# A change to a kernel

A Trainium2 kernel in raw Bass. Each change is traced through the code before it is run; then its result is given, and at the end why.

## The inputs

From the reference program:

~~~python
kernel_name = 'mk_gnn_ffn_d1_gnn_r8_0ffe34'
~~~

The reference program's inputs, by name, type and shape:

~~~text
x: float32 [6250, 256]
src: int32 [100000]
dst: int32 [100000]
L0_gnn_W: float32 [256, 256]
L0_gnn_att_src: float32 [8, 32]
L0_gnn_att_dst: float32 [8, 32]
L0_gnn_bias: float32 [256]
L0_gnn_ln_scale: float32 [256]
L0_gnn_ln_bias: float32 [256]
L0_ffn_W_gat: float32 [256, 16]
L0_ffn_att_src: float32 [4, 4]
L0_ffn_att_dst: float32 [4, 4]
L0_ffn_b_gat: float32 [16]
L0_ffn_ln_gamma: float32 [16]
L0_ffn_ln_beta: float32 [16]
L0_ffn_W1: float32 [4, 256, 512]
L0_ffn_b1: float32 [4, 512]
L0_ffn_W2: float32 [4, 512, 256]
L0_ffn_b2: float32 [4, 256]
L0_ffn_edge_index: int32 [2, 131072]
~~~

## The kernel

This version passes the check below. Parts that the changes do not touch are left out, as marked.

~~~python
import concourse.bass as bass
from concourse import mybir
from contextlib import ExitStack
N = 6250
T = 49
NP = T * 128
D = 256
BLK = 128
CH = 4
NSL = 4
CG = 8
HB = 512
HW = 576
SPREAD = 16.0
PRE2 = 24
# ... lines 16 to 26 left out
def build(nc, x_d, src_d, dst_d, W_d, as_d, ad_d, bias_d, lns_d, lnb_d, Wg_d, gas_d, gad_d, bg_d, gam_d, bet_d,
          W1_d, b1_d, W2_d, b2_d, ei_d, out_d):
    f32, i32, u32, i16, u16, f16, b16 = (mybir.dt.float32, mybir.dt.int32, mybir.dt.uint32, mybir.dt.int16, mybir.dt.uint16,
# ... lines 30 to 32 left out
    X = mybir.AxisListType.X
    ctx = ExitStack()
    with ctx:
        def sb(name, shape, dt=f32):
            return ctx.enter_context(nc.sbuf_tensor(name, shape, dt))
# ... lines 38 to 41 left out
        def sems(names):
            return [sem(n) for n in names.split()]
        flags = sb("flags", [1, 16], i32)
        g1, g2 = Graph(), Graph()
        g1.n, g1.E, g1.J, g1.H, g1.C = 1, 100000, 782, 8, 32
        g2.n, g2.E, g2.J, g2.H, g2.C = 2, 131072, 1024, 4, 4
        for q in (g1, g2):
# ... lines 49 to 53 left out
            q.K = -(-q.NCH // BLK)
            q.table = nc.dram_tensor(f"table{q.n}", (NP, q.R), f32).ap()
            q.asrc = nc.dram_tensor(f"asrc{q.n}", (NP, q.H), f32).ap()
            q.tm_d = nc.dram_tensor(f"tm{q.n}", (2 * q.K * 128,), i16).ap()
# ... lines 58 to 64 stand in the diff
        J1, K1, NC1 = g1.J, g1.K, g1.NCH
        J2, K2, NC2, W2 = g2.J, g2.K, g2.NCH, g2.W
        NG1 = NC1 // CG
        SECT = list(range(52, NC2 // W2, 2)) + [NC2 // W2]
        NSEC = len(SECT) - 1
        idx1f = sb("idx1", [128, 1664])
        g1.idx = idx1f[:, 0:NC1].bitcast(u32)
        g2.idx = sb("idx2", [128, NC2], u32)
# ... lines 73 to 79 stand in the diff
        acc1 = big[:, :].rearrange("p (t r) -> p t r", r=g1.R)
        acc2f = sb("acc2", [128, (T + 1) * g2.AR])
        acc2 = acc2f[:, :].rearrange("p (t r) -> p t r", r=g2.AR)
# ... lines 83 to 95 left out
        b2B = sb("b2B", [128, 4, D])
        b1c = sb("b1c", [128, 4, 4])
        iota = sb("iota", [128, 128])
        ident = sb("ident", [128, 128])
        ident16 = sb("ident16", [128, 128], b16)
        tri = sb("tri", [128, 128])
        ones = sb("ones", [128, 128])
        pidx = sb("pidx", [128, 9])
        rmask = sb("rmask", [128, 1])
        epsc = sb("epsc", [128, 1])
        iota16 = sb("iota16", [128, NC2], f16)
# ... lines 107 to 125 left out
        Sall = sb("Sall", [128, 3072])
# ... lines 127 to 129 left out
        STb = sb("STb", [128, 1024])
# ... lines 131 to 140 left out
        ad2 = big[:, T * g1.R:T * g1.R + 128].rearrange("p (c h) -> p c h", h=8)
# ... lines 142 to 145 left out
        pbank = [pb(f"pb{i}", [128, 512]) for i in range(8)]
# ... lines 147 to 165 left out
        Z16 = x_f[:, 6656:6752].bitcast(f16)[:, 0:177]
        selq = x_f[:, 6752:6784].bitcast(f16)[:, 0:T]
        sel2 = x_f[:, 6784:6784 + T]
        tri16 = x_f[:, 6848:6912].bitcast(f16)
# ... lines 170 to 175 left out
        Av = [x_f[:, 128 * n:128 * n + 64].bitcast(f16) for n in range(NB)]
        Ad = [x_f[:, 128 * n + 64:128 * n + 128].bitcast(f16) for n in range(NB)]
        Bv = [x_f[:, 512 + 288 * n:800 + 288 * n].bitcast(b16) for n in range(NB)]
        dcd = [x_f[:, 1664 + HW * n:1664 + HW * n + HW] for n in range(6)]
        W1s = early[:, 0:2048].rearrange("p (w k f) -> p w k f", w=2, k=2)
# ... lines 181 to 196 stand in the diff
        s_c, s_v, s_stage, s_cnt, p_tot, s_pair, p_flag, s_flag, s_fold = sems(
            "s_c s_v s_stage s_cnt p_tot s_pair p_flag s_flag s_fold")
        a_rs, s_mv, s_nb, a_xn, p_tr, v_xT, a_xT, p_ft, a_hc, v_tw = sems("a_rs s_mv s_nb a_xn p_tr v_xT a_xT p_ft a_hc v_tw")
        s_pk, p_pk, s_map, p_map, s_ready, s_tab = sems("s_pk p_pk s_map p_map s_ready s_tab")
        l_fu, l_su, l_ru, l_tmu, l_tmlu, s_fu, s_pu, s_tu = sems("l_fu l_su l_ru l_tmu l_tmlu s_fu s_pu s_tu")
        l_ta, l_tg = sems("l_ta1 l_ta2"), sems("l_tg1 l_tg2")
        xs = {n: sem("x_" + n) for n in ("v", "p", "z", "m", "go_p", "end_p")}
        l_g = sems("l_g0 l_g1")
        l_d1, s_dlT, v_oT, p_tp, a_w32, p_ad, v_z, a_ex, v_msg, p_sum, v_add = sems(
            "l_d1 s_dlT v_oT p_tp a_w32 p_ad v_z a_ex v_msg p_sum v_add")
        l_dr = sems("l_dr0 l_dr1")
        s_bF, v_mk, p_mk, s_dg, p_tot2, s_tm2, s_tails, s_base, p_ps, v_pk = sems(
            "s_bF v_mk p_mk s_dg p_tot2 s_tm2 s_tails s_base p_ps v_pk")
        s_lane, v_bv, a_av, p_pl, s_idx2 = sems("s_lane v_bv a_av p_pl s_idx2")
# ... lines 211 to 221 stand in the diff
        DONE2 = SECT[0] * W2
        def sort_order():
            yield 2000, [("keys",)]
# ... lines 225 to 243 left out
        for cost, step in sort_order():
# ... lines 245 to 249 left out
        for step, t in zip(sort_steps, due):
# ... lines 251 to 254 left out
        def ffn_order():
# ... lines 256 to 266 left out
            for bi in range(len(blk)):
                turns = ([up(bi + 1)] if bi + 1 < len(blk) else []) + [down(bi)]
                while turns:
                    for one in list(turns):
                        step = next(one, None)
                        if step is None:
                            turns.remove(one)
                        else:
                            yield step
                if blk[bi][1] == 12 and blk[bi][0] + 2 < 4:
                    yield [("weights", blk[bi][0] + 2)]
        ffn_steps = list(ffn_order())
        NFILL2 = 4 * CH * (SECT[0] + 2)
        taken = [PRE2 + n * PACE // 1000 for n in range(NFILL2 + 1)]
        LATE = min(taken[-1], len(ffn_steps))
        def ffn_at(n):
            return [op for s in ffn_steps[taken[n]:taken[n + 1]] for op in s]
        downs = {}
        for bi, (_, gi) in enumerate(blk):
# ... lines 286 to 299 stand in the diff
                for k in range(q.K):
# ... lines 301 to 307 stand in the diff
                s = ei % 2
                if ei >= 2:
                    sp.wait_ge(p_up, 4 * 13 * (ei - 1))
                else:
                    sp.wait_ge(s_tab, 2)
                    sp.wait_ge(a_hc, 2 * T)
                    sp.wait_ge(p_ft, 2 * T)
                    sp.wait_ge(l_h[0], 16 * 49)
                    sp.wait_ge(l_h[1], 16 * 49)
                sp.dma_start(W1s[:, s, :, :], W1_d[ei].rearrange("(k p) f -> p k f", p=128)).then_inc(l_w1[s], 16)
                if ei >= 2:
                    sp.wait_ge(p_dn, last_down[13 * (ei - 1) - 1] + 1)
                sp.dma_start(W2s[:, s, :, :], W2_d[ei].rearrange("(f p) d -> p f d", p=128)).then_inc(l_w1[s], 16)
            if op[0] == "down":
                _, bi, j = op
                n = downs[(bi, j)]
# ... lines 324 to 333 stand in the diff
                sp.dma_start(buf[0:127, :], ap[o:o + 127 * J1].rearrange("(p j) -> p j", j=J1)).then_inc(l_e1, 16)
                n = g1.E - 127 * J1 - o
                sp.dma_start(buf[127:128, 0:n], ap[o + 127 * J1:g1.E].rearrange("(p j) -> p j", p=1)).then_inc(l_e1, 16)
            for k in range(4):
                sp.dma_start(x_sb[:, 12 * k:12 * k + 12, :], xv[:, 12 * k:12 * k + 12, :]).then_inc(l_x, 16)
            sp.wait_ge(s_stage, 4)
            sp.dma_start(x_sb[0:N - 48 * 128, 48, :], x_d[48 * 128:N, :]).then_inc(l_x, 16)
            slow = dict(allow_slow_non_contiguous=True)
            sp.dma_start(Wt, W_d.rearrange("(k p) n -> p k n", p=128), **slow).then_inc(l_w, 16)
            sp.dma_start(Wx1[:, :, 0:D], W_d.rearrange("(k p) n -> p k n", p=128), **slow).then_inc(l_w, 16)
            sp.dma_start(Wx2[:, :, 0:16], Wg_d.rearrange("(k p) n -> p k n", p=128), **slow).then_inc(l_w, 16)
            for dst, srcap in ((attB[:, 0, :], as_d), (attB[:, 1, :], ad_d), (gatB[:, 0, :], gas_d), (gatB[:, 1, :], gad_d)):
                sp.dma_start(dst, srcap.rearrange("h c -> (h c)").partition_broadcast(128), **slow).then_inc(l_w, 16)
            for dst, srcap in ((biasB, bias_d), (lnsB, lns_d), (lnbB, lnb_d), (gB[:, 0, :], bg_d), (gB[:, 1, :], gam_d),
                               (gB[:, 2, :], bet_d)):
                sp.dma_start(dst, srcap.partition_broadcast(128), **slow).then_inc(l_w, 16)
# ... lines 350 to 385 left out
            for i in range(NG1):
                if i >= 2:
                    sp.wait_ge(v_oT, i - 1)
                sp.dma_start(DR[:, i % 2, :], dlT_d[CG * i:CG * i + CG, :].rearrange("c n -> (c n)").partition_broadcast(128)).then_inc(
                    l_dr[i % 2], 16)
                if i == MAPAT:
                    sp_tile_map(sp, g2, s_tm2, 1, l_tm2, l_tml2)
            sp.wait_ge(s_idx2, 2)
            for k in range(4):
# ... lines 395 to 400 stand in the diff
                sp.dma_start(g2.table[128 * i:128 * i + 128, :], hrow[:, m % 2, 0:g2.R]).then_inc(l_h[m % 2], 16)
# ... lines 402 to 419 stand in the diff
                if n < 24:
                    sp.wait_ge(v_out, 8 * n + 8)
                    sp.dma_start(out_d[n * 256:n * 256 + 256, :].rearrange("(t p) d -> p t d", p=128),
                                 x_sb[:, 2 * n:2 * n + 2, :]).then_inc(l_o, 16)
                else:
                    sp.wait_ge(v_out, 196)
                    sp.dma_start(out_d[48 * 128:N, :], x_sb[0:N - 48 * 128, 48, :]).then_inc(l_o, 16)
                if n + NY < 25:
                    yload(n + NY)
            sp.wait_ge(l_o, 16 * 25)
        def sp_true_peaks(sp, q, flagged, ready):
            reg = sp.alloc_register(f"sp_peak{q.n}")
            sp.wait_ge(s_flag, flagged)
            sp.load([reg], flags[0:1, q.n:q.n + 1])
            with sp.If_ne(reg, 0):
# ... lines 435 to 437 left out
        def g_true_peaks(g, q, flagged, ready):
            reg = g.alloc_register(f"g_peak{q.n}")
            rows = (big if q.n == 1 else early)[:, 0:q.NCH * q.H].rearrange("p (c h) -> p c h", h=q.H)
            g.wait_ge(s_flag, flagged)
            g.load([reg], flags[0:1, q.n:q.n + 1])
            with g.If_ne(reg, 0):
                g.wait_ge(s_ready, ready)
                g.wait_ge(l_ta[q.n - 1], 16)
                for c in range(q.NCH):
                    g.indirect_dma_start(out=rows[:, c, :], out_offset=None, in_=q.asrc,
                                         in_offset=bass.IndirectOffsetOnAxis(ap=q.idx[:, c:c + 1], axis=0)).then_inc(
                        l_tg[q.n - 1], 16)
            g.free_register(reg)
        def g_edges2(g, m, lo, hi, base):
            for i in range(lo, hi):
                s, r = i % 3, i - base
                if r >= 3:
                    g.wait_ge(m["v_ms"], 6 * (r - 2))
                for k in range(W2):
                    c = i * W2 + k
                    g.indirect_dma_start(out=Gt2[s][:, k, :], out_offset=None, in_=g2.table,
                                         in_offset=bass.IndirectOffsetOnAxis(ap=g2.idx[:, c:c + 1], axis=0)).then_inc(m["l_g"][s], 16)
        def pool_program(g):
            imp = dict(allow_small_or_imprecise_dtypes=True)
            g.iota(iota[:, :], [[1, 128]], base=0, channel_multiplier=0, **imp).then_inc(s_c, 1)
            g.iota(pidx[:, :], [[128, 9]], base=0, channel_multiplier=1, **imp).then_inc(s_c, 1)
            g.iota(iota16[:, :], [[1, NC2]], base=0, channel_multiplier=0, **imp).then_inc(s_c, 1)
# ... lines 465 to 474 left out
            for k in range(K1):
                for rb, rd in ((R1S, rowS_d), (R1D, rowD_d)):
                    g.indirect_dma_start(out=rb[:, k, :], out_offset=None, in_=rd,
                                         in_offset=bass.IndirectOffsetOnAxis(ap=pairu[:, k:k + 1], axis=0)).then_inc(l_blk, 16)
# ... lines 479 to 494 left out
            for i in range(NG1):
                for k in range(CG):
# ... lines 497 to 499 left out
                    g.indirect_dma_start(out=G1[:, i % 2, k, :], out_offset=None, in_=g1.table,
                                         in_offset=bass.IndirectOffsetOnAxis(ap=g1.idx[:, c:c + 1], axis=0)).then_inc(l_g[i % 2], 16)
            g_true_peaks(g, g2, 3, 2)
            g.wait_ge(s_tab, 2)
# ... lines 504 to 508 left out
            for n in range(NSEC):
                g.wait_ge(s_tails, NSEC)
                g.load([reg], flags[0:1, 4 + n:5 + n])
                with g.If_ne(reg, 0):
                    g.wait_ge(main2["v_ad"], DONE2)
                    g_edges2(g, tail2, SECT[n], SECT[n + 1], SECT[0])
            g.free_register(reg)
        def a_features(a, q, i, m, rs, nb):
            if i < T:
                if m >= 2:
                    a.wait_ge(p_tr, m - 1)
                a.activation(xn[:, i % 2, :], x_sb[:, i, :], ACT.Identity, scale=rs[:, i:i + 1], bias=nb[:, i:i + 1]).then_inc(a_xn, 1)
# ... lines 521 to 525 left out
            if 0 <= i - 2 < T:
# ... lines 527 to 530 left out
                a.copy(hrow[:, m2 % 2, 0:q.R], pbank[2 + m2 % 2][:, 0:q.R]).then_inc(a_hc, 1)
        def a_sort(a, op):
            if op[0] == "onehots":
# ... lines 534 to 539 left out
                a.activation(Ad[n], iota16[:, 0:128], ACT.Abs, scale=-1.0, bias=laneF[:, j:j + 1]).then_inc(a_av, 1)
                a.wait_ge(a_av, 2 * j + 1)
                a.activation(Av[n], Ad[n], ACT.Relu, scale=nuF[:, j:j + 1], bias=uF[:, j:j + 1]).then_inc(a_av, 1)
        def a_ffn(a, op):
            if op[0] == "up" and op[3] == 1:
                _, bi, f, _ = op
                ei, gi = blk[bi]
                n, nt, b = 4 * bi + f, groups[gi][1], 5 + (4 * bi + f) % 2
                a.wait_ge(p_up, n + 1)
                if bi >= 2:
# ... lines 550 to 575 stand in the diff
            a.activation(rs1[:, 0:T], mv1[:, 0:T, 1], ACT.Sqrt, bias=epsc[:, :]).then_inc(a_rs, 1)
            a.wait_ge(s_nb, 1)
            for i in range(T + 2):
                a_features(a, g1, i, i, rs1, nb1)
            for i in range(NG1 + 1):
                if i >= 1:
                    e = i - 1
                    a.wait_ge(v_z, 4 * e + 4)
                    a.activation(G1[:, e % 2, :, 256:264], z1b[:, e % 2, :, :], ACT.Exp).then_inc(a_ex, 1)
                if i < NG1:
                    a.wait_ge(p_tp, i + 1)
                    if i >= 2:
                        a.wait_ge(p_sum, CG * (i - 1))
                    a.copy(S1[:, i % 2, :, :].rearrange("p c n -> p (c n)"), pbank[0][:, :].bitcast(b16)).then_inc(a_w32, 1)
# ... lines 590 to 595 stand in the diff
                    if i >= 2:
                        a.wait_ge(v_f, 5 * (i - 2) + 3)
                    a.activation(xn[:, i % 2, :], x_sb[:, i, :], ACT.Identity, scale=rs1[:, i:i + 1],
# ... lines 599 to 604 left out
            for i in range(T + BT + 3):
# ... lines 606 to 608 left out
                if 0 <= i - 1 < T and ((i - 1) % BT == BT - 1 or i == T):
                    g = (i - 1) // BT
                    lo = g * BT
                    a.wait_ge(s_mv, 3 + g)
                    a.activation(rs3[:, lo:i], mv3[:, lo:i, 1], ACT.Sqrt, bias=epsc[:, :]).then_inc(a_rs, 1)
# ... lines 614 to 618 left out
            a.wait_ge(s_self, 1)
            a.activation(acc2[:, 0:T, 16:20], small4[:, :].rearrange("p (t h) -> p t h", h=4), ACT.Exp).then_inc(a_self, 1)
            a.wait_ge(s_start2, 1)
# ... lines 622 to 635 stand in the diff
                if n == LATE_SQRT:
                    a.wait_ge(s_sc, 1)
                    a.activation(late_ct, late_ct, ACT.Sqrt, scale=1.0 / 16, bias=epsc[:, :]).then_inc(a_sc, 1)
# ... lines 639 to 641 left out
                for step in ffn_steps[at:at + 2]:
                    for op in step:
                        a_ffn(a, op)
                at += 2
            for step in ffn_steps[at:]:
                for op in step:
                    a_ffn(a, op)
        BT = 7
# ... lines 650 to 655 left out
        gate = late2[:, 1176:1372].rearrange("p (t c) -> p t c", t=T)
        late_m1, late_ct = late2[:, 1372:1421], late2[:, 1421:1470]
        def fin_order():
            for i in range(T + 2):
                rows = [[("n", i), ("b", i), ("u", i)] if i < T else [], [("e", i - 1), ("s", i - 1)] if 0 <= i - 1 < T else [],
# ... lines 661 to 699 left out
        def p_peaks(pe, q, n):
            H = q.H
# ... lines 702 to 705 left out
        def peak_views(q):
            H = q.H
# ... lines 708 to 710 left out
        def p_true_peaks(pe, q, flagged, ready):
            H = q.H
            xd, xr, rows, Z, ZH = peak_views(q)
# ... lines 714 to 716 left out
            with pe.If_ne(reg, 0):
                pe.wait_ge(s_ready, ready)
                with pe.Fori(0, q.NCH) as i:
                    pe.wait_ge(xs["v"], 5)
                    for h in range(H):
                        pe.transpose(pbank[h // 4][:, 128 * (h % 4):128 * (h % 4) + 128], ZH[:, h, :], ident[:, :]).then_inc(xs["p"], 1)
# ... lines 723 to 757 left out
        def p_ffn(pe, op):
            if op[0] == "up":
                _, bi, f, k = op
                ei, gi = blk[bi]
                t0, nt = groups[gi]
                n, w, b = 4 * bi + f, ei % 2, 5 + (4 * bi + f) % 2
                if k == 0:
                    if f == 0 and gi == 0:
                        pe.wait_ge(l_w1[w], 32 * (ei // 2 + 1))
                    if n >= 2:
                        pe.wait_ge(a_gel, n - 1)
                t = pe.matmul(pbank[b][:, 0:nt * 128], W1s[:, w, k, f * 128:f * 128 + 128],
                              xT[:, t0:t0 + nt, k * 128:k * 128 + 128], start=k == 0, stop=k == 1)
                if k == 1:
                    t.then_inc(p_up, 1)
            if op[0] == "down":
                _, bi, j = op
                ei, gi = blk[bi]
                n, w = downs[(bi, j)], ei % 2
                b = (4, 7)[n % 2]
                if n >= 2:
                    pe.wait_ge(v_y, n - 1)
                for f in range(4):
                    if j == 0:
# ... lines 782 to 833 stand in the diff
            pe.matmul(pbank[0][:, 0:T], ones[:, :], cnt[:, :], start=True, stop=True).then_inc(p_tot, 1)
            pe.matmul(pbank[1][:, 0:T], tri[:, :], cnt[:, :], start=True, stop=True).then_inc(p_tot, 1)
            pe.matmul(pbank[2][:, 0:1], ones[:, :], small[:, 0:1], start=True, stop=True).then_inc(p_flag, 1)
# ... lines 837 to 840 left out
            for n, (b, w) in enumerate(((5, 0), (6, 1))):
                z3 = (tmp(4, f32, 896) if w == 0 else tmp(3, f32, 896)).rearrange("p (k n) -> p k n", n=128)
                for h, k0 in enumerate((0, 4)):
                    kn = min(4, K1 - k0)
                    pe.wait_ge(s_map, 1 if n == 0 and h == 0 else 1 + 2 * n + h)
                    for k in range(kn):
                        t = pe.transpose(pbank[b][:, k * 128:k * 128 + 128], z3[:, k0 + k, :], ident[:, :])
# ... lines 848 to 850 left out
            regs = [pe.alloc_register(f"per_{k}") for k in range(CG)]
            for i in range(NG1 + 1):
                if i < NG1:
                    if i == 0:
                        pe.wait_ge(s_tab, 1)
# ... lines 856 to 858 left out
                    if i >= 1:
                        pe.wait_ge(v_z, 4 * (i - 1) + 1)
# ... lines 861 to 863 left out
                    t.then_inc(p_ad, 1)
                    if i >= 1:
                        pe.wait_ge(a_w32, i)
                    for k in range(CG):
                        t = pe.transpose(pbank[0][:, :].bitcast(b16)[:, k * 128:k * 128 + 128], ST1[:, i % 2, k, :], ident16[:, :])
                    t.then_inc(p_tp, 1)
                for k in range(CG):
# ... lines 871 to 877 left out
                        pe.matmul(sbank[c % 3][:, 0:g1.R], S1[:, (i - 1) % 2, k, :], G1[:, (i - 1) % 2, k, :],
                                  start=True, stop=True).then_inc(p_sum, 1)
                    for op in sort_at(i * CG + k):
# ... lines 881 to 886 stand in the diff
                p_features(pe, g2, Wx2, i, T + i)
# ... lines 888 to 906 stand in the diff
                    p_ffn(pe, op)
        def vector_program(v):
# ... lines 909 to 929 left out
            def tile_counts(q, made):
# ... lines 931 to 934 left out
                if q.n == 2:
                    v.tensor_scalar(t128[:, 0:q.K], pidx[:, 0:q.K], q.cum[:, T - 1:T], -float(T), ALU.is_ge, ALU.mult).then_inc(*c.one())
                    v.wait_ge(*c.now())
                    v.tensor_tensor(tcn[:, 0:q.K], tcn[:, 0:q.K], t128[:, 0:q.K], ALU.add).then_inc(*c.one())
                    v.wait_ge(*c.now())
                v.tensor_scalar(tci[:, 0, 0:q.K], tcn[:, 0:q.K], float(q.AR), None, ALU.mult).then_inc(*c.one())
                v.wait_ge(*c.now())
                v.tensor_scalar(tci[:, 1, 0:q.K], tcn[:, 0:q.K], float(2 * q.H), None, ALU.mult).then_inc(made, 1)
# ... lines 943 to 945 left out
            v.memset(x_sb[:, T - 1, :], 0.0).then_inc(s_stage, 1)
# ... lines 947 to 952 left out
            for b in range(T):
                v.tensor_scalar(sc1, bF1, float(b), 0.0, ALU.is_equal, ALU.add, accum_out=cnt[:, b:b + 1]).then_inc(*c.one())
# ... lines 955 to 1054 left out
            for n, (b, w) in enumerate(((5, 0), (6, 1))):
                for h, k0 in enumerate((0, 4)):
                    kn = min(4, K1 - k0)
# ... lines 1058 to 1069 left out
            regs = [v.alloc_register(f"dvr_{k}") for k in range(2 * CG)]
# ... lines 1071 to 1088 left out
            def rows(i):
                s = i % 2
                v.wait_ge(l_dr[s], 16 * (i // 2 + 1))
                if i >= 2:
                    v.wait_ge(p_tp, i - 1)
                v.tensor_scalar(ST1[:, s, :, :].rearrange("p c n -> p (c n)"), DR[:, s, :], pidx[:, 0:1], None,
                                ALU.is_equal).then_inc(v_oT, 1)
# ... lines 1096 to 1172 left out
            for i in range(T + BT + 3):
                rows = []
# ... lines 1175 to 1319 left out
            v.tensor_reduce(m1, sc4, X, ALU.max).then_inc(*c.one())
# ... lines 1321 to 1345 left out
            v.tensor_reduce(ct, r1, X, ALU.add).then_inc(*c.one())
# ... lines 1347 to 1351 left out
            v.tensor_tensor(gate, r1, col(ct, 4), ALU.mult).then_inc(*c.one())
            for step in ffn_steps[at[0]:]:
                for op in step:
                    v_ffn(v, op)
            v.wait_ge(*c.now())
            for n in range(25):
                s = n % NY
                v.wait_ge(l_yr[s], 16 * (n // NY + 1))
                for j in range(1 if n == 24 else 2):
                    ti = 2 * n + j
# ... lines 1362 to 1368 stand in the diff
            v.reciprocal(rs[:, lo:hi], rs[:, lo:hi]).then_inc(*c.one())
            v.wait_ge(*c.now())
            v.scalar_tensor_tensor(nb[:, lo:hi], mv[:, lo:hi, 0], -1.0, rs[:, lo:hi], ALU.mult, ALU.mult).then_inc(s_nb, 1)
        def v_unsorted(v, c, shift7, prefix, padded_chunks, offsets, tile_counts):
            reg = v.alloc_register("v_flag0")
            v.wait_ge(s_flag, 1)
            v.load([reg], flags[0:1, 0:1])
            kept, c.sem, c.n = (c.sem, c.n), s_xv, 0
            with v.If_ne(reg, 0):
# ... lines 1378 to 1390 left out
                for b in range(T):
                    v.tensor_scalar(masku, bF1, float(b), None, ALU.is_equal).then_inc(*c.one())
# ... lines 1393 to 1412 left out
        def shift_table(v, c, q, n):
            H = q.H
            tabv = q.tab[:, 0:T * 2 * H].rearrange("p (t w) -> p t w", t=T)
            v.wait_ge(*c.now())
            v.tensor_reduce(small[:, 0:H], asall[:, :, 0:H].rearrange("p t h -> p h t"), X, ALU.max).then_inc(*c.one())
            v.tensor_reduce(small[:, H:2 * H], asall[:, :, 0:H].rearrange("p t h -> p h t"), X, ALU.min).then_inc(*c.one())
# ... lines 1419 to 1421 left out
            v.tensor_reduce(small[0:2 * H, 16:17], pbank[4][0:2 * H, 0:128], X, ALU.max).then_inc(*c.one())
            v.wait_ge(*c.now())
            v.tensor_scalar(small[0:2 * H, 0:2 * H], ident[0:2 * H, 0:2 * H], small[0:2 * H, 16:17], None, ALU.mult).then_inc(s_pk, 1)
# ... lines 1425 to 1435 left out
        def finish_shift(v, c, q):
            H = q.H
# ... lines 1438 to 1455 left out
        def v_true_peaks(v, q, own):
            H = q.H
            xd, xr, rows, Z, ZH = peak_views(q)
# ... lines 1459 to 1500 left out
        def v_sort(v, c, op, tile_counts):
# ... lines 1502 to 1647 left out
            if op[0] == "onehots":
# ... lines 1649 to 1651 left out
                v.tensor_scalar(Bv[j % NB], iota16[:, 0:HW], winF[:, j:j + 1], bE[:, j:j + 1], ALU.is_equal, ALU.mult).then_inc(v_bv, 1)
            if op[0] == "decode":
                w, step = op[1], op[2]
                R, E, M, L, A, Q = (t.bitcast(i32) for t in dcd)
# ... lines 1656 to 1677 left out
                if step == 2:
# ... lines 1679 to 1684 left out
                    v.tensor_scalar(Af, E, 0.0, 512.0, ALU.is_equal, ALU.mult).then_inc(*c.one())
# ... lines 1686 to 1689 left out
                if step == 3:
                    if w == 0:
                        o = slice(0, HW)
                    else:
                        reg = v.alloc_register("v_half")
                        v.load([reg], flags[0:1, 15:16])
                        o = bass.ds(v.snap(reg, min_val=0, max_val=NC2 - HW), HW)
                        v.free_register(reg)
# ... lines 1698 to 1700 left out
                    v.tensor_copy(g2.dl[:, o], Lf).then_inc(*c.one())
                    v.tensor_copy(g2.dl16[:, o], Lf).then_inc(s_idx2, 1)
                    v.wait_ge(*c.now())
                    v.wait_ge(s_idx2, w + 1)
                    if w == 1:
                        v.sem_inc(s_ready, 1)
        def v_ffn(v, op):
            if op[0] == "down":
# ... lines 1709 to 1734 stand in the diff
                    v.wait_ge(m["a_ex"], r - 1)
                v.tensor_tensor(z, G[:, :, 16:20], ad2[:, :, 0:4], ALU.add).then_inc(m["v_z"], 1)
                v.wait_ge(m["v_z"], 4 * r + 2)
                v.scalar_tensor_tensor(z, z, 0.2, z, ALU.mult, ALU.max).then_inc(m["v_z"], 1)
                v.wait_ge(m["v_z"], 4 * r + 3)
                v.tensor_tensor(z, z, ad2[:, :, 4:8], ALU.subtract).then_inc(m["v_z"], 1)
            def messages(i):
                r, G = i - base, Gt2[i % 3]
                hv = G[:, :, 0:16].rearrange("p c (h k) -> p c h k", k=4)
                parts = [Mb[i % 2][:, :, w, :] for w in range(3)]
                v.wait_ge(m["a_ex"], r + 1)
                v.tensor_tensor(hv, hv, G[:, :, 16:20].unsqueeze(3).broadcast_to([128, W2, 4, 4]), ALU.mult).then_inc(m["v_ms"], 1)
                v.wait_ge(m["v_ms"], 6 * r + 1)
                if r >= 2:
                    v.wait_ge(m["p_sm"], W2 * (r - 1))
                v.tensor_copy(parts[0], G).then_inc(m["v_ms"], 1)
                v.wait_ge(m["v_ms"], 6 * r + 2)
                v.tensor_tensor(G, G, parts[0], ALU.subtract).then_inc(m["v_ms"], 1)
                v.wait_ge(m["v_ms"], 6 * r + 3)
                v.tensor_copy(parts[1], G).then_inc(m["v_ms"], 1)
                v.wait_ge(m["v_ms"], 6 * r + 4)
                v.tensor_tensor(G, G, parts[1], ALU.subtract).then_inc(m["v_ms"], 1)
                v.wait_ge(m["v_ms"], 6 * r + 5)
                v.tensor_copy(parts[2], G).then_inc(m["v_ms"], 1)
            def whole(n):
                v.wait_ge(m["p_sm"], 8 * (n - 2 * base) + 8)
                v.tensor_reduce(sums2[n % 2], pbank[2 + n % 2][:, 0:480].rearrange("p (c w r) -> p c r w", w=3, r=20), X,
                                ALU.add).then_inc(m["v_wh"], 1)
            def add(c):
                rc = c - base * W2
                rg = 4 * (c // CH % 2)
                if c % CH == 0:
                    v.load(regs[rg:rg + 4], g2.tm[0:1, c:c + CH])
                if rc % 8 == 0:
                    v.wait_ge(m["v_wh"], rc // 8 + 1)
                if rc:
                    v.wait_ge(m["v_ad"], rc)
                o = acc2f[:, bass.ds(v.snap(regs[rg + c % CH], min_val=0, max_val=T * g2.AR), 20)]
# ... lines 1773 to 1787 stand in the diff
                            if n % 8 == 0:
                                whole(n // 8 - 1)
                            add(n - 8)
                        if fill:
                            for op in ffn_at(nf):
                                v_ffn(v, op)
                            nf += 1
            whole(hi * 2 - 1)
            for n in range(hi * W2 - 8, hi * W2):
                add(n)
            for r in regs:
                v.free_register(r)
# ... lines 1800 to 1802 left out
        def _(e):
            sync_program(e)
        @block.scalar
        def _(e):
            scalar_program(e)
        @block.vector
        def _(e):
            vector_program(e)
        @block.tensor
        def _(e):
            tensor_program(e)
        @block.gpsimd
        def _(e):
# ... lines 1816 to 1834 left out
~~~

## The check

Each version is built for the chip and then run in the instruction-level simulator with its race detector on. The run must end, and the outputs must be finite and agree with the reference within bounds. A version can fail by a data race, a semaphore race, a deadlock, NaN or inf, wrong values, a read of memory that it has not written, or a refusal by the build. The simulator fills memory that was never written with NaN and refuses most reads of bytes that still belong to an earlier tile.

## Change 1, to the kernel above

~~~diff
--- before.py
+++ after.py
@@ -58,7 +58,8 @@
             q.dl = sb(f"dl{q.n}", [128, q.NCH])
             q.dl16 = sb(f"dlh{q.n}", [128, q.NCH], f16) if q.n == 2 else None
             q.tab = sb(f"tab{q.n}", [128, (T + 1) * 2 * q.H])
-            q.tm = sb(f"tmr{q.n}", [1, 2 * q.K * 128], i16)
+            q.tmf = sb(f"tmr{q.n}", [128, 2 * q.K * 128], i16)
+            q.tm = q.tmf[0:1, :]
             q.cum = sb(f"cum{q.n}", [128, q.n * T])
             q.flagrow = sb(f"fr{q.n}", [1, 8])
             q.peak = sb(f"peak{q.n}", [128, 2 * q.H])
@@ -73,7 +74,7 @@
         slots1 = nc.dram_tensor("slots1", (NC1 * BLK, 2), i32).ap()
         rowS_d = nc.dram_tensor("rowS", (J1, BLK), i32).ap()
         rowD_d = nc.dram_tensor("rowD", (J1, BLK), i32).ap()
-        Y_d = nc.dram_tensor("Y", (NP, 4, D), f32).ap()
+        Y_d = nc.dram_tensor("Y", (25, 4, 128, 2 * D), f32).ap()
         big = sb("big", [128, (T + 1) * g1.R])
         x_f = sb("x_sb", [128, T * D])
         x_sb = x_f[:, :].rearrange("p (t d) -> p t d", d=D)
@@ -181,16 +182,22 @@
         W2s = early[:, 2048:4096].rearrange("p (w f d) -> p w f d", w=2, f=4)
         Gt2 = [z.rearrange("p (c r) -> p c r", r=20) for z in (g1.dl[:, 0:320], g1.dl[:, 320:640], g1.tab[:, 0:320])]
         Mb = [z.bitcast(b16).rearrange("p (c w r) -> p c w r", w=3, c=W2) for z in (g1.tab[:, 320:800], early[:, 4096:4576])]
-        S2 = Sall[:, :].bitcast(b16).rearrange("p (s c n) -> p s c n", s=3, c=W2)
-        ST2 = STb[:, 0:512].bitcast(b16).rearrange("p (s c n) -> p s c n", s=2, c=CH)
+        S2 = Sall[:, 0:2048].bitcast(b16).rearrange("p (s c n) -> p s c n", s=2, c=W2)
+        DR2 = Sall[:, 2048:3072].bitcast(f16).rearrange("p (s n) -> p s n", s=2)
+        ST2 = STb[:, :].bitcast(b16).rearrange("p (s c n) -> p s c n", s=2, c=8)
+        dlT2 = STb[:, 448:1024].bitcast(f16).rearrange("p (k n) -> p k n", n=128)
+        dlT2_d = nc.dram_tensor("dlT2", (K2 * 128, 128), f16).ap()
         tab3f = g2.dl[:, 0:600].bitcast(b16)
+        tabw = g2.dl[:, 600:984].bitcast(b16).rearrange("p (s n) -> p s n", s=2)
         z2 = [z.rearrange("p s c h -> p (s c h)")[:, 0:64].rearrange("p (c h) -> p c h", h=4) for z in (zb, zc)]
         hh = Gb[:, :, :, :].rearrange("p s c r -> p (s c r)")[:, 0:4096].rearrange("p (s f n) -> p s f n", s=2, f=4)
-        Yb = idx1f[:, 0:1536].rearrange("p (s t d) -> p s t d", s=3, t=2)
+        Yb = [z.rearrange("p (t d) -> p t d", t=2)
+              for z in (idx1f[:, 0:512], idx1f[:, 512:1024], idx1f[:, 1024:1536], g1.tmf[:, 0:1024].bitcast(f32))]
+        NYB = len(Yb)
         groups = [(4 * i, 4) for i in range(12)] + [(48, 1)]
         blk = [(ei, gi) for ei in range(4) for gi in range(13)]
         NY = 6
-        Yr = big[:, 0:NY * 2048].rearrange("p (s t e d) -> p s t e d", s=NY, t=2, e=4)
+        Yr = big[:, 0:NY * 2048].rearrange("p (s e t d) -> p s e t d", s=NY, e=4, t=2)
         l_e1, l_e2, l_x, l_w, l_row, l_blk, l_tm1, l_tml1, l_tm2, l_tml2 = sems(
             "l_e1 l_e2 l_x l_w l_row l_blk l_tm1 l_tml1 l_tm2 l_tml2")
         l_h = sems("l_h0 l_h1")
@@ -211,11 +218,13 @@
         l_x2 = sems("l_x2_0 l_x2_1 l_x2_2 l_x2_3 l_x2_4")
         s_xz, a_x1, v_f, a_eu, v_st, a_ln, v_l, s_raw = sems("s_xz a_x1 v_f a_eu v_st a_ln v_l s_raw")
         s_self, a_self, s_start2 = sems("s_self a_self s_start2")
-        names2 = "v_oh p_tp a_st p_ad v_z a_ex v_ms p_sm v_wh v_ad"
+        names2 = "v_st v_oh a_tw p_ad v_z a_ex v_ms p_sm v_wh v_ad"
         main2 = dict(zip(names2.split(), sems(" ".join(n + "2" for n in names2.split()))))
         tail2 = dict(zip(names2.split(), sems(" ".join(n + "z" for n in names2.split()))))
         main2["l_g"], tail2["l_g"] = sems("l_gg0 l_gg1 l_gg2"), sems("l_gz0 l_gz1 l_gz2")
-        l_w1, l_y = sems("l_w10 l_w11"), sems("l_y0 l_y1 l_y2")
+        main2["l_dr"], tail2["l_dr"] = sems("l_dq0 l_dq1"), sems("l_dz0 l_dz1")
+        p_d2, a_d2, l_d2 = sems("p_d2 a_d2 l_d2")
+        l_w1, l_y = sems("l_w10 l_w11"), sems("l_y0 l_y1 l_y2 l_y3")
         p_up, a_gel, p_dn, v_y = sems("p_up a_gel p_dn v_y")
         s_sc, a_sc, v_out, l_o = sems("s_sc a_sc v_out l_o")
         l_yr = sems("l_yr0 l_yr1 l_yr2 l_yr3 l_yr4 l_yr5")
@@ -286,14 +295,14 @@
             for j in range(groups[gi][1]):
                 downs[(bi, j)] = len(downs)
         last_down = {bi: downs[(bi, groups[gi][1] - 1)] for bi, (_, gi) in enumerate(blk)}
-        stores, slot_of, slot_uses = {}, {}, [0, 0, 0]
+        stores, slot_of = {}, {}
         ny = 0
         for (bi, j), n in downs.items():
             slot_of[n] = ny
             if j % 2 or groups[blk[bi][1]][1] == 1:
-                stores[n] = (ny % 3, 16 * (ny // 3 + 1))
+                stores[n] = ny % NYB
                 ny += 1
-        y_end = [16 * len([1 for s, _ in stores.values() if s == k]) for k in range(3)]
+        y_end = [16 * len([1 for s in stores.values() if s == k]) for k in range(NYB)]
         def sp_tile_map(sp, q, made, value, lt, ll):
             sp.wait_ge(made, value)
             for w in range(2):
@@ -301,7 +310,7 @@
                     sp.dma_start(q.tm_d[(w * q.K + k) * 128:(w * q.K + k + 1) * 128].rearrange("(p o) -> p o", o=1),
                                  tci[:, w, k:k + 1]).then_inc(lt, 16)
             sp.wait_ge(lt, 16 * 2 * q.K)
-            sp.dma_start(q.tm[:, :], q.tm_d.rearrange("(a n) -> a n", a=1)).then_inc(ll, 16)
+            sp.dma_start(q.tm, q.tm_d.rearrange("(a n) -> a n", a=1)).then_inc(ll, 16)
         def sp_ffn(sp, op):
             if op[0] == "weights":
                 ei = op[1]
@@ -324,10 +333,28 @@
                 if n in stores:
                     ei, gi = blk[bi]
                     t0, nt = groups[gi]
-                    ti, k, sl = t0 + j, (1 if nt == 1 else 2), stores[n][0]
+                    ti, k, sl = t0 + j, (1 if nt == 1 else 2), stores[n]
                     sp.wait_ge(v_y, n + 1)
-                    sp.dma_start(Y_d[(ti - k + 1) * 128:(ti + 1) * 128, ei, :].rearrange("(t p) d -> p t d", p=128),
-                                 Yb[:, sl, 0:k, :]).then_inc(l_y[sl], 16)
+                    sp.dma_start(Y_d[ti // 2, ei, :, 0:k * D], Yb[sl][:, 0:k, :].rearrange("p t d -> p (t d)")).then_inc(l_y[sl], 16)
+        def sp_rows2(sp, m, n, base):
+            r = n - 2 * base
+            if r >= 2:
+                sp.wait_ge(m["v_st"], r - 1)
+            sp.dma_start(DR2[:, n % 2, :], dlT2_d[8 * n:8 * n + 8, :].rearrange("c n -> (c n)").partition_broadcast(128)).then_inc(
+                m["l_dr"][n % 2], 16)
+        def sp_edges2(sp, m, lo, hi, base, fill):
+            nf = 0
+            sp_rows2(sp, m, 2 * lo, base)
+            sp_rows2(sp, m, 2 * lo + 1, base)
+            for i in range(lo, hi + 2):
+                for u in range(4):
+                    if u in (1, 2) and i + 1 < hi:
+                        sp_rows2(sp, m, 2 * i + 1 + u, base)
+                    for k in range(CH):
+                        if fill:
+                            for op in ffn_at(nf):
+                                sp_ffn(sp, op)
+                            nf += 1
         def sync_program(sp):
             sp.wait_ge(s_stage, 3)
             for buf, ap, o in ((src1, src_d, 0), (dst1, dst_d, 0), (nxt1, dst_d, 1)):
@@ -395,6 +422,8 @@
                 sp.dma_start(x_sb[:, 12 * k:12 * k + 12, :], xv[:, 12 * k:12 * k + 12, :]).then_inc(l_x2[k], 16)
             sp.wait_ge(s_xz, 1)
             sp.dma_start(x_sb[0:N - 48 * 128, 48, :], x_d[48 * 128:N, :]).then_inc(l_x2[4], 16)
+            sp.wait_ge(a_d2, 3)
+            sp.dma_start(dlT2_d.rearrange("(k p) n -> p k n", p=128), dlT2).then_inc(l_d2, 16)
             for i in range(T):
                 m = T + i
                 sp.wait_ge(a_hc, m + 1)
@@ -402,18 +431,31 @@
             sp_true_peaks(sp, g2, 3, 1 + 1)
             sp_ffn(sp, ("weights", 0))
             sp_ffn(sp, ("weights", 1))
-            for step in ffn_steps:
+            sp.wait_ge(l_d2, 16)
+            for step in ffn_steps[0:PRE2]:
+                for op in step:
+                    sp_ffn(sp, op)
+            sp_edges2(sp, main2, 0, SECT[0], 0, True)
+            reg = sp.alloc_register("sp_tail")
+            for n in range(NSEC):
+                sp.wait_ge(s_tails, NSEC)
+                sp.load([reg], flags[0:1, 4 + n:5 + n])
+                with sp.If_ne(reg, 0):
+                    sp.wait_ge(main2["v_ad"], DONE2)
+                    sp_edges2(sp, tail2, SECT[n], SECT[n + 1], SECT[0], False)
+            sp.free_register(reg)
+            for step in ffn_steps[LATE:]:
                 for op in step:
                     sp_ffn(sp, op)
             sp.wait_ge(p_dn, len(downs))
-            for k in range(3):
+            for k in range(NYB):
                 sp.wait_ge(l_y[k], y_end[k])
             def yload(n):
                 s, k = n % NY, (1 if n == 24 else 2)
                 if n >= NY:
                     sp.wait_ge(v_out, 8 * (n - NY) + 8)
-                sp.dma_start(Yr[:, s, 0:k, :, :].rearrange("p t e d -> p t (e d)"),
-                             Y_d[256 * n:256 * n + 128 * k, :, :].rearrange("(t p) e d -> p t (e d)", p=128)).then_inc(l_yr[s], 16)
+                sp.dma_start(Yr[:, s, :, 0:k, :].rearrange("p e t d -> p e (t d)"),
+                             Y_d[n, :, :, 0:k * D].rearrange("e p c -> p e c")).then_inc(l_yr[s], 16)
             for n in range(NY):
                 yload(n)
             for n in range(25):
@@ -550,26 +592,36 @@
                     a.wait_ge(p_dn, last_down[bi - 2] + 1)
                 a.activation(hh[:, bi % 2, f, 0:nt * 128], pbank[b][:, 0:nt * 128], ACT.Gelu,
                              bias=b1c[:, ei, f:f + 1]).then_inc(a_gel, 1)
-        def a_edges2(a, m, lo, hi, base, fill):
+        def a_edges2(a, m, lo, hi, base, fill, tag):
+            regs = [a.alloc_register(f"acr{tag}_{k}") for k in range(W2)]
             nf = 0
+            def tables(i, u):
+                r = i - base
+                if u == 0:
+                    a.load(regs, g2.tm[0:1, i * W2:i * W2 + W2])
+                    if r >= 2:
+                        a.wait_ge(m["p_ad"], 4 * (r - 2) + 4)
+                for k in range(u * CH, u * CH + CH):
+                    t = a.copy(tabw[:, i % 2, 24 * k:24 * k + 24],
+                               tab3f[:, bass.ds(a.snap(regs[k], min_val=0, max_val=T * 24), 24)])
+                t.then_inc(m["a_tw"], 1)
+            for u in range(4):
+                tables(lo, u)
             for i in range(lo, hi + 2):
                 for u in range(4):
-                    if i < hi:
-                        n = 4 * (i - base) + u
-                        a.wait_ge(m["p_tp"], n + 1)
-                        if n >= 2:
-                            a.wait_ge(m["p_ad"], n - 1)
-                        a.copy(ST2[:, n % 2, :, :].rearrange("p c n -> p (c n)"),
-                               pbank[0][:, :].bitcast(b16)[:, 0:CH * 128]).then_inc(m["a_st"], 1)
                     if u == 0 and lo <= i - 1 < hi:
                         r = i - 1 - base
                         a.wait_ge(m["v_z"], 4 * r + 4)
                         a.activation(Gt2[(i - 1) % 3][:, :, 16:20], z2[(i - 1) % 2], ACT.Exp).then_inc(m["a_ex"], 1)
+                    if i + 1 < hi:
+                        tables(i + 1, u)
                     for k in range(CH):
                         if fill:
                             for op in ffn_at(nf):
                                 a_ffn(a, op)
                             nf += 1
+            for r in regs:
+                a.free_register(r)
         def scalar_program(a):
             a.wait_ge(s_c, 9)
             a.wait_ge(s_mv, 1)
@@ -590,6 +642,9 @@
                 for k in range(CG):
                     for op in sort_at(i * CG + k):
                         a_sort(a, op)
+            for h, kn in enumerate((4, 4, 1)):
+                a.wait_ge(p_d2, h + 1)
+                a.copy(dlT2[:, 4 * h:4 * h + kn, :].rearrange("p k n -> p (k n)"), pbank[5 + h][:, 0:128 * kn]).then_inc(a_d2, 1)
             for i in range(T + 2):
                 if i < T:
                     a.wait_ge(l_x2[i // 12], 16)
@@ -622,14 +677,16 @@
             for step in ffn_steps[0:PRE2]:
                 for op in step:
                     a_ffn(a, op)
-            a_edges2(a, main2, 0, SECT[0], 0, True)
+            a.wait_ge(s_tab, 2)
+            a.wait_ge(l_tml2, 16)
+            a_edges2(a, main2, 0, SECT[0], 0, True, "b")
             reg = a.alloc_register("a_tail")
             for n in range(NSEC):
                 a.wait_ge(s_tails, NSEC)
                 a.load([reg], flags[0:1, 4 + n:5 + n])
                 with a.If_ne(reg, 0):
                     a.wait_ge(main2["v_ad"], DONE2)
-                    a_edges2(a, tail2, SECT[n], SECT[n + 1], SECT[0], False)
+                    a_edges2(a, tail2, SECT[n], SECT[n + 1], SECT[0], False, f"z{n}")
             a.free_register(reg)
             at = LATE
             for n in range(1, LATE_OPS + 1):
@@ -782,52 +839,40 @@
                         pe.wait_ge(a_gel, 4 * bi + f + 1)
                     t = pe.matmul(pbank[b][:, 0:D], hh[:, bi % 2, f, j * 128:j * 128 + 128], W2s[:, w, f, :], start=f == 0, stop=f == 3)
                 t.then_inc(p_dn, 1)
-        def p_edges2(pe, m, lo, hi, base, fill, tag):
-            regs = [pe.alloc_register(f"per{tag}_{k}") for k in range(4)]
+        def p_edges2(pe, m, lo, hi, base, fill):
             nf = 0
-            def adst(n):
+            def lookups(n):
                 i, u = divmod(n, 4)
                 r = i - base
-                pe.load(regs, g2.tm[0:1, n * CH:n * CH + CH])
-                pe.wait_ge(m["a_st"], n - 4 * base + 1)
-                if r >= 1:
-                    pe.wait_ge(m["v_z"], 4 * (r - 1) + 1)
-                for k in range(CH):
-                    o = (u * CH + k) * 24
-                    t = pe.matmul(pbank[1][:, o:o + 24], ST2[:, n % 2, k, :],
-                                  tab3f[:, bass.ds(pe.snap(regs[k], min_val=0, max_val=T * 24), 24)], start=True, stop=True)
+                pe.wait_ge(m["a_tw"], n - 4 * base + 1)
+                pe.wait_ge(m["v_st"], 2 * r + u // 2 + 1)
+                if r >= 2:
+                    pe.wait_ge(m["v_z"], 4 * (r - 2) + 1)
+                for k in range(u * CH, u * CH + CH):
+                    t = pe.matmul(pbank[i % 2][:, 24 * k:24 * k + 24], ST2[:, k // 8, k % 8, :], tabw[:, i % 2, 24 * k:24 * k + 24],
+                                  start=True, stop=True)
                 t.then_inc(m["p_ad"], 1)
             for i in range(lo, hi + 2):
                 for u in range(4):
-                    if i < hi:
-                        n = 4 * (i - base) + u
-                        pe.wait_ge(m["v_oh"], n + 1)
-                        if n >= 1:
-                            pe.wait_ge(m["a_st"], n)
-                        for k in range(CH):
-                            t = pe.transpose(pbank[0][:, :].bitcast(b16)[:, k * 128:k * 128 + 128], S2[:, i % 3, u * CH + k, :],
-                                             ident16[:, :])
-                        t.then_inc(m["p_tp"], 1)
-                    if u == 0 and lo <= i - 1 < hi:
-                        adst(4 * i - 1)
-                    if u and i < hi:
-                        adst(4 * i + u - 1)
                     for k in range(CH):
                         c = (i - 2) * W2 + u * CH + k
                         if c >= lo * W2:
                             rc = c - base * W2
                             if u == 0 and k == 0:
                                 pe.wait_ge(m["v_ms"], 6 * (i - 2 - base) + 6)
+                            if k == 0:
+                                pe.wait_ge(m["v_oh"], 4 * (i - 2 - base) + u + 1)
                             if rc >= 16 and rc % 8 == 0:
                                 pe.wait_ge(m["v_wh"], rc // 8 - 1)
-                            pe.matmul(pbank[2 + c // 8 % 2][:, c % 8 * 60:c % 8 * 60 + 60], S2[:, (i - 2) % 3, u * CH + k, :],
+                            pe.matmul(pbank[2 + c // 8 % 2][:, c % 8 * 60:c % 8 * 60 + 60], S2[:, i % 2, u * CH + k, :],
                                       Mb[i % 2][:, u * CH + k, :, :], start=True, stop=True).then_inc(m["p_sm"], 1)
+                        if k == 2 and u >= 2 and i < hi:
+                            lookups(4 * i + 2 * u - 4)
+                            lookups(4 * i + 2 * u - 3)
                         if fill:
                             for op in ffn_at(nf):
                                 p_ffn(pe, op)
                             nf += 1
-            for r in regs:
-                pe.free_register(r)
         def tensor_program(pe):
             pe.wait_ge(s_c, 9)
             pe.wait_ge(s_cnt, 1)
@@ -881,6 +926,12 @@
                         p_sort(pe, op)
             for r in regs:
                 pe.free_register(r)
+            pe.wait_ge(s_idx2, 2)
+            for k in range(K2):
+                n = min(128, NC2 - 128 * k)
+                t = pe.transpose(pbank[5 + k // 4][0:n, 128 * (k % 4):128 * (k % 4) + 128], g2.dl[:, 128 * k:128 * k + n], ident[:, :])
+                if k % 4 == 3 or k == K2 - 1:
+                    t.then_inc(p_d2, 1)
             for i in range(T + 1):
                 if i == 0:
                     pe.wait_ge(v_add, NC1)
@@ -888,19 +939,18 @@
             p_peaks(pe, g2, 1)
             p_true_peaks(pe, g2, 3, 2)
             pe.wait_ge(s_tab, 2)
-            pe.wait_ge(l_tml2, 16)
             pe.wait_ge(s_start2, 1)
             for step in ffn_steps[0:PRE2]:
                 for op in step:
                     p_ffn(pe, op)
-            p_edges2(pe, main2, 0, SECT[0], 0, True, "b")
+            p_edges2(pe, main2, 0, SECT[0], 0, True)
             reg = pe.alloc_register("p_tail")
             for n in range(NSEC):
                 pe.wait_ge(s_tails, NSEC)
                 pe.load([reg], flags[0:1, 4 + n:5 + n])
                 with pe.If_ne(reg, 0):
                     pe.wait_ge(main2["v_ad"], DONE2)
-                    p_edges2(pe, tail2, SECT[n], SECT[n + 1], SECT[0], False, f"z{n}")
+                    p_edges2(pe, tail2, SECT[n], SECT[n + 1], SECT[0], False)
             pe.free_register(reg)
             for step in ffn_steps[LATE:]:
                 for op in step:
@@ -1362,7 +1412,7 @@
                     for ei in range(4):
                         if ei:
                             v.wait_ge(v_out, 4 * ti + ei)
-                        v.scalar_tensor_tensor(x_sb[:, ti, :], Yr[:, s, j, ei, :], gate[:, ti, ei:ei + 1], x_sb[:, ti, :],
+                        v.scalar_tensor_tensor(x_sb[:, ti, :], Yr[:, s, ei, j, :], gate[:, ti, ei:ei + 1], x_sb[:, ti, :],
                                                ALU.mult, ALU.add).then_inc(v_out, 1)
         def rstd(v, c, mv, rs, nb, lo, hi, n):
             v.wait_ge(a_rs, n)
@@ -1709,26 +1759,33 @@
                 _, bi, j = op
                 ei = blk[bi][0]
                 n = downs[(bi, j)]
-                sl = slot_of[n] % 3
+                sl = slot_of[n] % NYB
                 v.wait_ge(p_dn, n + 1)
-                if slot_of[n] >= 3:
-                    v.wait_ge(l_y[sl], 16 * (slot_of[n] // 3))
-                v.tensor_tensor(Yb[:, sl, j % 2, :], pbank[(4, 7)[n % 2]][:, 0:D], b2B[:, ei, :], ALU.add).then_inc(v_y, 1)
+                if slot_of[n] >= NYB:
+                    v.wait_ge(l_y[sl], 16 * (slot_of[n] // NYB))
+                v.tensor_tensor(Yb[sl][:, j % 2, :], pbank[(4, 7)[n % 2]][:, 0:D], b2B[:, ei, :], ALU.add).then_inc(v_y, 1)
         def v_edges2(v, m, lo, hi, base, fill, tag):
             regs = [v.alloc_register(f"dvr{tag}_{k}") for k in range(8)]
             nf = 0
             def onehot(n):
                 i, u = divmod(n, 4)
                 r = n - 4 * base
-                if r >= 12:
-                    v.wait_ge(m["p_sm"], (r - 12) * CH + CH)
-                v.tensor_tensor(S2[:, i % 3, u * CH:u * CH + CH, :], iota16[:, 0:128].unsqueeze(1).broadcast_to([128, CH, 128]),
+                if r >= 8:
+                    v.wait_ge(m["p_sm"], (r - 8) * CH + CH)
+                v.tensor_tensor(S2[:, i % 2, u * CH:u * CH + CH, :], iota16[:, 0:128].unsqueeze(1).broadcast_to([128, CH, 128]),
                                 g2.dl16[:, n * CH:n * CH + CH].unsqueeze(2).broadcast_to([128, CH, 128]),
                                 ALU.is_equal).then_inc(m["v_oh"], 1)
+            def rows(i, h):
+                r = 2 * (i - base) + h
+                v.wait_ge(m["l_dr"][h], 16 * (i - base + 1))
+                if r >= 2:
+                    v.wait_ge(m["p_ad"], 2 * (r - 2) + 2)
+                v.tensor_scalar(ST2[:, h, :, :].rearrange("p c n -> p (c n)"), DR2[:, h, :], pidx[:, 0:1], None,
+                                ALU.is_equal).then_inc(m["v_st"], 1)
             def score(i):
                 r, G, z = i - base, Gt2[i % 3], z2[i % 2]
                 v.wait_ge(m["p_ad"], 4 * r + 4)
-                v.tensor_reduce(ad2, pbank[1][:, 0:W2 * 24].rearrange("p (c w h) -> p c h w", w=3, h=8), X, ALU.add).then_inc(m["v_z"], 1)
+                v.tensor_reduce(ad2, pbank[i % 2][:, 0:W2 * 24].rearrange("p (c w h) -> p c h w", w=3, h=8), X, ALU.add).then_inc(m["v_z"], 1)
                 v.wait_ge(m["v_z"], 4 * r + 1)
                 v.wait_ge(m["l_g"][i % 3], 16 * W2 * (len([k for k in range(base, i + 1) if k % 3 == i % 3])))
                 if r >= 2:
@@ -1773,15 +1830,15 @@
                 v.tensor_tensor(o, o, sums2[c // 8 % 2][:, c % 8, :], ALU.add).then_inc(m["v_ad"], 1)
             v.wait_ge(l_tml2, 16)
             for i in range(lo, hi + 2):
-                if i == lo:
-                    onehot(4 * i)
                 if lo <= i - 2:
                     messages(i - 2)
                 for u in range(4):
-                    if i < hi and 4 * i + u + 1 < 4 * hi:
-                        onehot(4 * i + u + 1)
+                    if i < hi and u < 2:
+                        rows(i, u)
                     if u == 0 and lo <= i - 1 < hi:
                         score(i - 1)
+                    if lo <= i - 1 < hi:
+                        onehot(4 * (i - 1) + u)
                     for k in range(CH):
                         n = (i - 2) * W2 + u * CH + k
                         if n - 8 >= lo * W2:
~~~

### Trace

1. Hunks in order.
- `q.tmf` becomes [128, 2·K·128] i16; `q.tm` is its row 0.
- `Y_d` becomes (25, 4, 128, 512).
- `S2` shrinks to two slots, `DR2` takes `Sall[:, 2048:3072]`, `ST2` takes all of `STb`. `dlT2` lies in `STb[:, 448:1024]`, `dlT2_d` is new DRAM, `tabw` lies in `g2.dl[:, 600:984]`. `Yb` has four slots, and `Yr` is reordered to s, e, t, d.
- Semaphores: `v_st`, `a_tw`, `l_dr`, `p_d2`, `a_d2`, `l_d2` and a fourth `l_y` arrive; `p_tp2` and `a_st2` leave.
- SP: store bookkeeping, store and load shapes, `sp_rows2`, `sp_edges2`, the `dlT2` spill, and a paced FFN.
- ACT: three copies into `dlT2`; `tables` replaces the copies of the transposes.
- PE: nine transposes of `g2.dl` into banks 5 to 7; `lookups` uses banks 0 and 1.
- DVE: `rows`, `onehot` one trip later, `score` from bank `i % 2`, and four `Yb` slots.

2. Sizes. `STb` has 1024 words, or 2048 bf16 = 2·8·128. `dlT2` has 576 words, or 1152 f16 = 9·128. `S2` has 2048 words = 2·16·128 bf16. `DR2` has 1024 words = 2·1024 f16. `tabw` has 384 words = 2·384 bf16, and 384 = 16·24. `Yb[3]` has 1024 i16 = 512 f32. The `tmr` tensors gain partitions but no bytes per partition, because the same bytes are reserved on all 128 already. `Yb[3]` needs 2·K1·128 ≥ 1024, so K1 ≥ 4. The map transposes take `k0 = 4` with `kn = min(4, K1 - 4)`, so K1 exceeds 4.

3. Making `dlT2`. Does PE read `g2.dl` too early? It waits for `s_idx2` ≥ 2, which `v.tensor_copy(g2.dl16[:, o], Lf).then_inc(s_idx2, 1)` raises just after the copy to `g2.dl` on the same engine. The first copy signals only on `c`. The Trainium skill calls the VectorE queue strict FIFO, and after every DVE op the next does not start until the pipe empties; the second copy's completion therefore follows the first's. That skill also warns against same-engine read-after-write without a semaphore, but here another engine reads after the later completion. It stays a small risk.

4. Layout of the spill. The transpose puts chunk 128k+p on partition p and edges along the free axis. `dlT2_d.rearrange("(k p) n -> p k n")` makes row 128k+p equal chunk 128k+p. `dlT2_d[8 * n:8 * n + 8, :]` is eight chunks, so n = 2i+h gives chunks 16i+8h onward. `rows(i, h)` compares with `pidx[:, 0:1]`, giving [destination, edge], and the matmul with `tabw` gives [edge, 24]. The orientation is right, and `ST2[:, k // 8, k % 8, :]` matches half h.

5. Last block. If NC2 < 1152, the transpose fills only n rows of bank 7, but ACT copies all 128 partitions from `pbank[7][:, 0:128]`. The surplus rows become rows of `dlT2_d` at or past NC2, which no `sp_rows2` reads. Whether those PSUM bytes were written earlier depends on sort lines left out. This stays open.

6. Banks 5 to 7 versus earlier readers. PE issues these transposes before `pe.wait_ge(v_add, NC1)`. If `sbank` held any of 5 to 7, DVE could still be reading. The definition of `sbank` is left out. Sort banks are finished by `s_idx2` = 2. No printed line shows a clash.

7. Is `dlT2` overwritten before it is spilled? `rows(0, 0)` waits for `l_dr`, whose DMA SP issues only after `sp.wait_ge(l_d2, 16)`. Closed for `ST2`. ACT writes `dlT2` after `p_d2`, which follows all phase-1 transposes that read `ST1`, since matmuls complete in order. Other aliases of `STb` are not printed.

8. `tabw` in `g2.dl`. ACT writes it after `s_tab` 2, long after `p_d2` certified the transposes. It reads `tab3f` at offset up to T·24 = 1176, plus 24 = 1200, the exact width. The registers load the same `g2.tm` entries PE loaded before.

9. The `DR2` ring. n = 0 and 1 are issued up front. At i = 0, u = 1 issues n = 2 after `v_st` ≥ 1; u = 2 issues n = 3 after `v_st` ≥ 2. DVE waits `l_dr[h]` ≥ 16(i+1), and each semaphore has one DMA in flight. The initial write into `Sall` follows `s_tab`, `a_hc` and `p_ft` in `("weights", 0)`. In a tail section with lo = base+2, r = 4 waits for 3, consistent with cumulative counts.

10. `ST2` and `tabw` reuse. `rows(i, h)` waits `p_ad` ≥ 4(i−1)+2h+2 relative to base, both lookups of the same half one trip back. `tables(i, 0)` waits 4(r−2)+4, every lookup of trip i−2 in that `tabw` slot. PE waits `a_tw` ≥ n+1 and `v_st` ≥ 2r+u//2+1.

11. Banks 0 and 1. Lookups for trip r wait `v_z` ≥ 4(r−2)+1, the reduce of the previous user of the bank. While DVE reads bank (i−1)%2, PE writes i%2. ACT no longer touches bank 0. No collision.

12. `S2` with two slots. At DVE trip i, `onehot(4(i-1)+u)` waits `p_sm` ≥ 4(r−8)+4, so chunks of trip i−3 in the same quarter are consumed; PE did them in its trip i−1. PE at trip i reads `S2[i % 2]` for i−2, with `v_oh` ≥ 4(i−2)+u+1, produced in DVE trip i−1. At the last, DVE i = hi makes onehots of hi−1, and PE i = hi+1 uses them.

13. Is there a cycle? For trip i=5: DVE `rows(5,0)` needs SP's n = 10, issued in SP trip 4 at u = 1, after FFN stores of slots below 68. Those need DVE `v_y` from slots below 68, earlier than DVE slot 80. `score(4)` needs lookups 16 to 19, PE trip 4, u = 2 and 3. Those need `rows(4, ·)` and `tables(4, ·)`, the latter in ACT trip 3. `tables(5,0)` in ACT trip 4 needs lookups of trip 3. `messages(3)` needs `a_ex` 4, from ACT trip 4 after `score(3)` in DVE trip 4. PE trip 5 starts after `messages(3)`. Every edge points to an earlier place. SP makes 4·CH·(SECT[0]+2) fill calls and resumes at `LATE`, as the others do.

14. Y. The store of odd ti goes to pair `ti // 2` with columns (t, d); tile 48 goes to pair 24 with k = 1. The load gives [p, e, (t d)], and the reader uses `Yr[:, s, ei, j, :]`. Slot reuse waits `16 * (slot_of[n] // NYB)`, and stores use the same modulus; the final wait covers four semaphores.

15. Operands: tensor_scalar from f16 with an fp32 pointer scalar to bf16 in SBUF, an ACT copy in SBUF, and an fp32 transpose into PSUM are all legal. ACT gains 16 registers, freed afterwards; its limit is not shown.

16. Weighing. The riskiest new access is `ST2` overwriting `dlT2` while the spill reads it, closed by `sp.wait_ge(l_d2, 16)` ahead of every `l_dr` DMA. Residual risks are hidden aliases in `STb` and `Sall`, the identity of `sbank`, and surplus rows of bank 7. No printed line leads to a failure, so a pass is expected.

Verdict before the run: it passes the check (chance of passing: 75 in 100).

### Result

The version produced NaN or inf.

~~~text
NonfiniteError: STb has 1070 nonfinite elements, 0.7256401909722222%
~~~

## Trying a fix

Step 5. The message's 1070 elements at 0.7256% give 147456 = 128·1152, exactly the `dlT2` view of `STb` that the spill reads; likely they are bank 7's surplus rows. Both the last ACT copy and the spill must stop at row `NC2 - 1024`, since narrowing one alone leaves stale bytes read.

~~~diff
--- before.py
+++ after.py
@@ -424,5 +424,6 @@
             sp.dma_start(x_sb[0:N - 48 * 128, 48, :], x_d[48 * 128:N, :]).then_inc(l_x2[4], 16)
             sp.wait_ge(a_d2, 3)
-            sp.dma_start(dlT2_d.rearrange("(k p) n -> p k n", p=128), dlT2).then_inc(l_d2, 16)
+            sp.dma_start(dlT2_d[0:1024, :].rearrange("(k p) n -> p k n", p=128), dlT2[:, 0:8, :]).then_inc(l_d2, 16)
+            sp.dma_start(dlT2_d[1024:NC2, :], dlT2[0:NC2 - 1024, 8, :]).then_inc(l_d2, 16)
             for i in range(T):
                 m = T + i
@@ -432,5 +433,5 @@
             sp_ffn(sp, ("weights", 0))
             sp_ffn(sp, ("weights", 1))
-            sp.wait_ge(l_d2, 16)
+            sp.wait_ge(l_d2, 32)
             for step in ffn_steps[0:PRE2]:
                 for op in step:
@@ -643,7 +644,8 @@
                     for op in sort_at(i * CG + k):
                         a_sort(a, op)
-            for h, kn in enumerate((4, 4, 1)):
+            for h, (kn, pn) in enumerate(((4, 128), (4, 128), (1, NC2 - 1024))):
                 a.wait_ge(p_d2, h + 1)
-                a.copy(dlT2[:, 4 * h:4 * h + kn, :].rearrange("p k n -> p (k n)"), pbank[5 + h][:, 0:128 * kn]).then_inc(a_d2, 1)
+                a.copy(dlT2[0:pn, 4 * h:4 * h + kn, :].rearrange("p k n -> p (k n)"),
+                       pbank[5 + h][0:pn, 0:128 * kn]).then_inc(a_d2, 1)
             for i in range(T + 2):
                 if i < T:
~~~

The last copy and the second spill DMA now cover only the rows that the ninth transpose wrote, and `sp_rows2` reads no row at or past `NC2`. `l_d2` gets 32 from two DMAs and the wait asks for 32. If a left-out alias of `STb` made the nonfinite elements instead, the message will stay. The paced edge loops after the spill have not run yet, so a second fault may show. A pass is somewhat more likely than not. Chance of passing: 66 in 100.

The patched version passed the check.

The run confirms that the rows of the ninth block from `NC2 - 1024` on were the source; the patched version was not run on a chip. The value of `NC2` and the earlier writers of bank 7 are in lines left out, so the page does not show which step left those bytes. The count of 1070 is no multiple of 128, so not every surplus element was nonfinite. The patch cures the fault: the surplus is neither copied nor spilled, and no overlap or part of the change is given up. "Both the last ACT copy and the spill must stop" is not proven: the message named `STb`, not bank 7, and no run narrowed the spill alone.

## Why change 1 failed

The rule is that a view that a copy or a spill reads on the way must be finite under this check, whether or not a later step uses all its rows. Rows that no step has given meaning carry no promise of being finite. It comes from the check, whose outputs must be finite and which refused a nonfinite view on the way. Before the change, lookups took their one-hots from transposes of whole `S2` chunks, so no partial block existed.

On a chip only wasted bytes would move: `dlT2_d[8 * n:8 * n + 8, :]` stays below row `NC2`, so the surplus reaches no result.

The trace in hindsight. Step 5 reached the place and did not settle it. It left open only whether those PSUM bytes had been written earlier. It did not count the spill as a reader, nor ask whether bytes written earlier are finite once they are copied to f16. The `min` in the PE loop and the full-height ACT copy, both printed, showed the mismatch. Step 16 listed the surplus rows as a residual risk, yet said that no printed line leads to a failure, and it ranked `ST2` overwriting `dlT2` as the riskiest new access.

Step 3 takes the emptied pipe for proof of completion, and that support is false. The Trainium skill's page "VectorE: DVE Perf Modes" says that the DRAIN is a start-to-start gap and not a data-visibility fence, so the pipe emptying does not prove that the `g2.dl` copy is visible. The patched version keeps that order, and no run faulted it. The recounts in steps 9 and 10 hold.

To carry over. Where a change transposes a partial last block and moves it on at full height, compare the rows written with the rows each copy and DMA reads, counting the copy and the spill as readers even if nothing later uses those rows.
